# A change to a kernel

A Trainium2 kernel in raw Bass. Each change is traced through the code before it is run; then its result is given, and at the end why.

## The inputs

The reference program's inputs, by name, type and shape:

~~~text
x: float32 [100000, 64]
src: int32 [25000]
dst: int32 [25000]
edge_attr_32: float32 [25000, 32]
edge_attr_8: float32 [25000, 8]
edge_type_16: int32 [25000]
edge_weight1: float32 [25000, 1]
L0_gnn_W_src: float32 [64, 64]
L0_gnn_b_src: float32 [64]
L0_gnn_W_tgt: float32 [64, 64]
L0_gnn_b_tgt: float32 [64]
L0_gnn_W_edge: float32 [64, 8]
L0_gnn_b_edge: float32 [64]
L0_gnn_W1: float32 [64, 192]
L0_gnn_b1: float32 [64]
L0_gnn_W2: float32 [32, 64]
L0_gnn_b2: float32 [32]
L0_gnn_W3: float32 [1, 32]
L0_gnn_b3: float32 [1]
L1_gnn_W_out: float32 [64, 64]
L1_gnn_b_out: float32 [64]
L1_gnn_attn_w: float32 [128]
L1_gnn_res_W: float32 [64, 64]
L1_gnn_res_b: float32 [64]
L2_gnn_W_msg_w: float32 [96, 64]
L2_gnn_W_msg_b: float32 [64]
L2_gnn_W_apply_w: float32 [128, 64]
L2_gnn_W_apply_b: float32 [64]
L3_gnn_weight: float32 [16, 64, 64]
~~~

## The kernel

This version passes the check below. Parts that the changes do not touch are left out, as marked.

~~~python
from contextlib import ExitStack
import concourse.bass as bass
from concourse import mybir
F32 = mybir.dt.float32
BF16 = mybir.dt.bfloat16
I32 = mybir.dt.int32
ALU = mybir.AluOpType
ACT = mybir.ActivationFunctionType
AX = mybir.AxisListType
N, E, F, P = 100000, 25000, 64, 128
REL = 16
CW = 512
CH = -(-E // (2 * CW))
SLOTS = CH * 2 * CW
TILES = SLOTS // P
TPC = TILES // CH
RP = TILES // 2
NB = 4 * CH
NPAD = NB * 2 * CW
EPS = 1e-5
SLOPE = 0.01
NO_ROW = 1 << 20
NEG = -1.0e30
assert NPAD >= N and CH % 2 == 1
NODES = {"l0": (0, 27), "l1a": (27, 62), "l1b": (62, NB + 3)}
COLUMN = [n % 4 * 2 + n // 4 for n in range(TPC)]
LAST_TILES = [s for n, s in enumerate(COLUMN) if (CH - 1) * 2 * CW + n * P < E]
LOOK = [(0, 1, 2), (3, 4, 5), (6, 7)]
PIECES = ["eye", "cen", "w_src", "w_tgt", "w_srcT", "w1aT", "w1bT", "w1cT", "w2T", "w3rep",
          "res_wT", "w_outT", "w_tgtI", "attn_rep", "msg1", "app1", "app2", "w_edge", "msg2"]
COLS = ["b_src", "b_tgt", "b_edge", "b1", "b2", "b3", "res_b", "b_out", "msg_b", "app_b",
        "attn1_0", "attn1_1", "attn2_0", "attn2_1"]
ROWS = 16 * TPC
LN = {f"{what}{who}": 1 for what in ("sq", "ss", "sd", "rs") for who in "DS"}
BOTH = {"scan": 2, "carry": 2, "msg": 1, "cD": 1, "cS": 1, "D": 1, "S": 1, **LN}
STAGES = ["l0", "l1a", "l1b", "l2", "l3"]
COUNT = {
# ... lines 38 to 52 left out
RINGS = {"rows": 4, "rowsD": 4, "attr": 2, "stream": 2, "inv": 2, "rel": 2, "tab": 2, "out": 2, "in": 2, "stored": 2}
def chunk(c):
    return 0 <= c < CH
def block(i):
    return 0 <= i < NB
def nodes(stage, t, steps):
    lo, hi = NODES[stage]
    return range(lo + (hi - lo) * t // steps, lo + (hi - lo) * (t + 1) // steps)
def build(nc, x, xT, dst_col, nxt_col, src_col, src_run, dst_run, base_col, place, attr8T, attr32T,
          rel_flat, weight_col, wpack, cpack, relpack, out):
    with ExitStack() as ctx:
        def sb(name, shape, dt=F32):
            return ctx.enter_context(nc.sbuf_tensor(name, shape, dt))
        sems = {}
        def sem(name):
            if name not in sems:
                sems[name] = ctx.enter_context(nc.semaphore(name))
            return sems[name]
        def ring_of(stage, what):
            return 1 if stage == "a" and what == "out" else RINGS.get(what, 1)
        def signal(name, c):
            stage, _, what = name.partition("_")
            ring = ring_of(stage, what)
            own = f"a_{what}" if stage == "a" else what
            assert what in COUNT[stage], name
            return sem(own if ring == 1 else f"{own}{c % ring}")
        def done(name, c, part=None):
            if c < 0 or part == 0 and c == 0:
                return sem("consts"), 1
            stage, _, what = name.partition("_")
            ring, per = ring_of(stage, what), COUNT[stage][what]
            earlier = STAGES[:STAGES.index(stage)] if stage in STAGES else []
            before = sum(COUNT[s].get(what, 0) * len(range(c % ring, CH, ring)) for s in earlier)
            return signal(name, c), before + per * (c // ring) + (per if part is None else part)
        dtab = [nc.dram_tensor(f"dtab{l}", (SLOTS, F), F32, kind="Internal").ap() for l in (1, 2, 3)]
        keep_flat = nc.dram_tensor("keep_flat", (SLOTS,), F32, kind="Internal").ap()
        inv_flat = nc.dram_tensor("inv_flat", (SLOTS,), F32, kind="Internal").ap()
        attn_flat = nc.dram_tensor("attn_flat", (SLOTS,), F32, kind="Internal").ap()
        S = sb("S", [P, CH * CW])
        D = sb("D", [P, CH * CW])
        dstc = sb("dstc", [P, TILES], I32)
        srcc = sb("srcc", [P, TILES], I32)
        nxtc = sb("nxtc", [P, TILES], I32)
        qcol = sb("qcol", [P, TILES], I32)
        outc = sb("outc", [P, TILES], I32)
        wcol = sb("wcol", [P, TILES])
        key = sb("key", [P, TILES])
        spot = sb("spot", [P, TILES])
# ... lines 101 to 115 left out
        NT = sb("NT", [P, 13, CW])
        EB = sb("EB", [P, 12, CW])
# ... lines 118 to 122 left out
        rowbuf = sb("rowbuf", [1, 4, TILES + 2])
        ends = sb("ends", [RP, 4, 2])
        first = sb("first", [RP, 2])
        table = sb("table", [RP, 2, P + 1])
        base = sb("base", [RP, 2])
        placec = sb("placec", [P, P])
        near = sb("near", [RP, 3, 3 * P], I32)
        step = sb("step", [RP, 2, 2, 3 * P])
        bank = [ctx.enter_context(nc.psum_tensor(f"bank{i}", [P, CW], F32)) for i in range(8)]
        def W(name, k=P, m=P):
            return w[0:k, PIECES.index(name), 0:m]
        def col(name, m=P):
            return cols[0:m, COLS.index(name):COLS.index(name) + 1]
        A1, B1, M0, M1, WOC = (folded[:, i, :] for i in range(5))
        eye = W("eye")
        cen = W("cen")
        def rows64(t):
            return t.rearrange("p (s f) -> p s f", f=F)
        def bcast8(t):
            return t.rearrange("p (s o) -> p s o", o=1).broadcast_to([P, 8, F])
        def cs(c):
            return bass.ds(c * CW, CW)
        def tc(c):
            return bass.ds(c * TPC, TPC)
        def quarter(t, j):
            return t[:, j * P:(j + 1) * P]
        def chunk_rows(t, c, s):
            return t[:, c * CW + s * F:c * CW + (s + 1) * F]
        def half_row(flat, c, h):
            return flat[bass.ds(c * 2 * CW + h * CW, CW)].rearrange("(o n) -> o n", o=1).broadcast_to([F, CW])
# ... lines 153 to 162 left out
        junk = EB[:, 11, :]
# ... lines 164 to 169 left out
        def rt(i):
            return EB[0:RP, i, 0:2 * P].rearrange("p (g n) -> p g n", g=2)
        block_ = ctx.enter_context(nc.Block())
        @block_.sync
        def _(sp):
            sp.dma_start(dstc[:, :], dst_col).then_inc(sem("dstc_in"), 16)
            sp.dma_start(srcc[:, :], src_col).then_inc(sem("srcc_in"), 16)
            sp.dma_start(w[:, :, :], wpack.rearrange("p (n m) -> p n m", m=P)).then_inc(sem("weights_in"), 16)
            sp.dma_start(cols[:, :], cpack).then_inc(sem("weights_in"), 16)
            sp.dma_start(relw[:, :, :], relpack[:, 0:REL // 2 * F].rearrange("p (k m) -> p k m", m=F)
                         ).then_inc(sem("weights_in"), 16)
            sp.dma_start(relid[:, :], relpack[:, REL // 2 * F:]).then_inc(sem("weights_in"), 16)
            for i, at in enumerate((P, P + 1, P + 2, 1, 2)):
                sp.dma_start(rt(7 + i).bitcast(I32),
                             dst_run[at:at + SLOTS].rearrange("(g p n) -> p g n", g=2, n=P)
                             ).then_inc(sem("runs_in"), 16)
            sp.dma_start(base[:, :], base_col).then_inc(sem("runs_in"), 16)
            sp.dma_start(placec[:, :], place.rearrange("(o n) -> o n", o=1).broadcast_to([P, P])
                         ).then_inc(sem("runs_in"), 16)
            sp.dma_start(nxtc[:, :], nxt_col).then_inc(sem("index_in"), 16)
            sp.dma_start(wcol[:, :], weight_col).then_inc(sem("index_in"), 16)
            def node_load(i):
                if block(i):
                    sp.wait_ge(*done("a_c0", i - 2))
                    sp.dma_start(node_in[i % 2], xT[:, cs(i)]).then_inc(signal("a_in", i), 16)
            def node_store(i):
                if block(i):
                    sp.wait_ge(*done("a_out", i))
                    sp.dma_start(out[bass.ds(i * 1024, 1024), :].rearrange("(p s) f -> p (s f)", p=P),
                                 node_out[i % 2]).then_inc(signal("a_stored", i), 16)
            def node_io(i):
                node_load(i + 1)
                node_store(i - 3)
            def attr_in(c):
                if chunk(c):
                    sp.wait_ge(*done("l0_z1", c - 2))
                    sp.dma_start(attr[0:16, c % 2, :], attr8T[:, cs(c)]).then_inc(signal("l0_attr", c), 16)
            def near_in(c, g):
                if chunk(c):
                    sp.wait_ge(*done("l0_step", c - 1, g + 1))
                    n = len(LOOK[g]) * P
                    sp.dma_start(near[:, g, 0:n],
                                 src_run[bass.ds(c * 2 * CW + LOOK[g][0] * P, n)].rearrange("(o n) -> o n", o=1)
                                 .broadcast_to([RP, n])).then_inc(signal("l0_near", c), 16)
            def keep_in(stage, c):
                if chunk(c):
                    sp.wait_ge(*done(f"{stage}_scan", c - 2))
                    for h in range(2):
                        sp.dma_start(stream[h * F:(h + 1) * F, 0, c % 2, :], half_row(keep_flat, c, h)
                                     ).then_inc(signal(f"{stage}_stream", c), 16)
            node_load(0)
            attr_in(0)
            for g in range(len(LOOK)):
                near_in(0, g)
            sp.wait_ge(sem("keep_run"), 1)
            sp.dma_start(keep_flat.rearrange("(g p n) -> p g n", g=2, n=P), runs[:, 0, :, :]
                         ).then_inc(sem("flat_out"), 16)
            sp.wait_ge(sem("flat_out"), 16)
            keep_in("l0", 0)
# ... lines 229 to 249 left out
            def attn_in(c):
                if chunk(c):
                    sp.wait_ge(*done("l1b_msg", c - 2))
                    for h in range(2):
                        sp.dma_start(stream[h * F:(h + 1) * F, 1, c % 2, :], half_row(attn_flat, c, h)
                                     ).then_inc(signal("l1b_stream", c), 16)
# ... lines 256 to 262 left out
            def inv_in(c):
                if chunk(c):
                    sp.wait_ge(*done("l2_msg", c - 2))
                    sp.dma_start(attr[:, c % 2, :], attr32T[:, cs(c)]).then_inc(signal("l2_attr", c), 16)
                    for h in range(2):
                        sp.dma_start(stream[h * F:(h + 1) * F, 1, c % 2, :], half_row(inv_flat, c, h)
                                     ).then_inc(signal("l2_inv", c), 16)
# ... lines 270 to 273 left out
            def rel_half(c, h):
                v = rel_flat[bass.ds(c * 2 * CW + h * CW, CW)].rearrange("(o n) -> o n", o=1)
                return v.broadcast_to([P, CW])
            def rel_in(c):
                if chunk(c):
                    sp.wait_ge(*done("l3_mask", c - 2))
                    sp.dma_start(stream[:, 1, c % 2, :].bitcast(I32), rel_half(c, 0)).then_inc(signal("l3_rel", c), 16)
                    sp.dma_start(relB[c % 2].bitcast(I32), rel_half(c, 1)).then_inc(signal("l3_rel", c), 16)
            sp.wait_ge(*done("l2_msg", CH - 1))
            sp.wait_ge(*done("l2_scan", CH - 1))
# ... lines 284 to 289 left out
            for c in (CH - 2, CH - 1):
                sp.wait_ge(*done("l3_out", c))
        @block_.gpsimd
        def _(pool):
            last_node, last_row = (pool.to_reg(v) for v in (N - 1, SLOTS - 1))
            pool.memset(token[:, :], 0.0).then_inc(sem("turn"), 1)
            pool.memset(D[:, cs(CH - 1)], 0.0).then_inc(sem("pads"), 1)
            pool.memset(S[:, cs(CH - 1)], 0.0).then_inc(sem("pads"), 1)
            pool.memset(ones_b[:, :], 1.0).then_inc(sem("consts"), 1)
            pool.memset(one[:, :], 1.0).then_inc(sem("consts"), 1)
            pool.memset(epsc[:, 0:1], EPS).then_inc(sem("consts"), 1)
            pool.memset(epsc[:, 1:2], EPS * EPS).then_inc(sem("consts"), 1)
            pool.memset(brow[:, :, :], 0.0).then_inc(sem("consts"), 1)
            pool.memset(carry[:, :], 0.0).then_inc(sem("consts"), 1)
            turns = [1]
            def carry_waits():
                pool.wait_ge(sem("turn"), turns[0])
                pool.tensor_tensor(token[:, 0:1], token[:, 1:2], token[:, 2:3], ALU.add).then_inc(sem("turn"), 1)
                turns[0] += 1
            def tiles_of(c):
                return LAST_TILES if c == CH - 1 else range(TPC)
            def share(c):
                return ROWS // len(tiles_of(c))
            def gather(rows, dest, source, bound, index, c):
                for s in tiles_of(c):
                    pool.indirect_dma_start(
                        chunk_rows(dest, c, s), None, source,
                        bass.IndirectOffsetOnAxis(ap=index[:, c * TPC + s:c * TPC + s + 1], axis=0),
                        bounds_check=bound, oob_is_err=False).then_inc(signal(rows, c), share(c))
            pool.wait_ge(sem("pads"), 2)
            pool.wait_ge(sem("dstc_in"), 16)
            pool.wait_ge(sem("srcc_in"), 16)
            for c in range(CH):
                pool.wait_ge(*done("l0_rowsD", c - 4))
# ... lines 324 to 327 left out
            def layer(stage, prev, l, index):
                for c in range(CH - 2, CH):
                    pool.wait_ge(*done(f"{prev}_tab", c))
                pool.wait_ge(*done(f"{prev}_S", CH - 1))
                for c in range(CH):
                    pool.wait_ge(*done(f"{stage}_rows", c - 4))
                    carry_waits()
                    gather(f"{stage}_rows", S, dtab[l - 1], last_row, qcol, c)
                    yield c
# ... lines 337 to 339 left out
            def node_scale(i):
                if block(i - 3):
                    i -= 3
                    pool.wait_ge(*done("a_rs2", i))
                    pool.wait_ge(*done("a_out", i - 1))
                    pool.tensor_tensor(rows64(node_out[i % 2]), rows64(node_out[i % 2]), bcast8(asmall[:, 2, 2, :]),
                                       ALU.mult).then_inc(signal("a_out", i), 1)
# ... lines 347 to 357 left out
            def final_scatter(c):
                pool.wait_ge(*done("l3_D", c))
                carry_waits()
                for s in tiles_of(c):
                    pool.indirect_dma_start(
                        out[:, :], bass.IndirectOffsetOnAxis(ap=outc[:, c * TPC + s:c * TPC + s + 1], axis=0),
                        dn[c % 2][:, s * F:(s + 1) * F], None,
                        bounds_check=last_node, oob_is_err=False).then_inc(signal("l3_out", c), share(c))
# ... lines 366 to 371 left out
                final_scatter(c)
        @block_.tensor
        def _(pe):
            pe.wait_ge(sem("weights_in"), 64)
            pe.wait_ge(sem("consts"), 6)
            pe.wait_ge(sem("eye_plus"), 2)
            fold = bank[6]
            pe.matmul(fold[:, 0:128], W("w_src"), W("w1aT"), start=True, stop=True)
            pe.matmul(fold[:, 128:256], W("w_tgt"), W("w1bT"), start=True, stop=True)
            pe.matmul(fold[:, 256:384], W("w_tgtI"), cen, start=True, stop=True)
            pe.matmul(fold[:, 384:512], W("res_wT"), cen, start=True, stop=True).then_inc(sem("fold"), 1)
            f2 = bank[7]
            pe.matmul(f2[:, 0:128], W("w_outT"), cen, start=True, stop=True)
# ... lines 385 to 398 left out
            def two_level(loc, last, off):
# ... lines 400 to 402 left out
                for g in range(2):
                    mm = pe.matmul(bank[7][0:1, g * RP:(g + 1) * RP], loc[:, g, last:last + 1],
                                   eye[0:RP, 0:RP], start=True, stop=True)
                mm.then_inc(sem("tl_row"), 1)
                pe.wait_ge(sem("tl_carry"), n + 1)
                for g in range(2):
# ... lines 409 to 412 left out
            def static_rows():
                pe.wait_ge(sem("ends_static"), 3)
                for q in range(3):
                    if q:
                        pe.wait_ge(sem("static_row"), q)
                    for g in range(2):
                        mm = pe.matmul(bank[7][0:1, g * RP:(g + 1) * RP], ends[:, q, g:g + 1],
                                       eye[0:RP, 0:RP], start=True, stop=True)
                    mm.then_inc(sem("static_T"), 1)
                pe.wait_ge(sem("static_row"), 3)
            def tile_product(dest, terms, bias):
                if bias is not None:
                    pe.matmul(dest[:, :], ones_b[:, :], brow[:, bias, :], start=True, stop=True)
                for j in range(4):
                    for n, (rows, weight) in enumerate(terms):
                        mm = pe.matmul(quarter(dest, j), quarter(rows, j), weight,
                                       start=bias is None and n == 0, stop=True, skip_group_check=True)
                return mm
            def turn(dest, rows):
                for j in range(4):
                    mm = pe.transpose(quarter(dest, j), quarter(rows, j), eye)
                return mm
            def node_first(i):
                if block(i - 1):
                    pe.wait_ge(*done("a_x1", i - 1))
                    pe.wait_ge(*done("a_x1T", i - 2))
                    turn(bank[2], node_x1).then_inc(signal("a_T1", i - 1), 1)
                if block(i - 3):
                    pe.wait_ge(*done("a_r", i - 3))
                    tile_product(bank[3], [(node_r, cen)], None).then_inc(signal("a_c2", i - 3), 1)
                if block(i):
                    pe.wait_ge(*done("a_in", i))
                    pe.wait_ge(*done("a_x1", i - 1))
                    tile_product(bank[0], [(node_in[i % 2], M0)], 0).then_inc(signal("a_c0", i), 1)
# ... lines 447 to 459 left out
            def node_step(i):
                node_first(i)
                node_second(i)
            pe.wait_ge(sem("fold_used"), 7)
            pe.wait_ge(sem("brow"), 3)
            pe.wait_ge(sem("table"), 1)
            def look(c, g):
                pe.wait_ge(*done("l0_step", c, g + 1))
                at = (c * len(LOOK) + g) % 2
                for n in range(len(LOOK[g])):
                    for half in range(2):
                        mm = pe.matmul(bank[4][:, n * (P + 1):(n + 1) * (P + 1)],
                                       step[:, at, half, n * P:(n + 1) * P], table[:, half, :],
                                       start=half == 0, stop=half == 1, skip_group_check=True)
                mm.then_inc(signal("l0_row", c), 1)
            for t in range(CH + 2):
                f, m, b = t, t - 1, t - 2
# ... lines 477 to 609 left out
            def l3_centre(c):
                pe.wait_ge(*done("l3_rD", c))
                pe.wait_ge(*done("l3_addD", c - 1))
                tile_product(bank[0], [(rL, cen)], None).then_inc(signal("l3_cD", c), 1)
            def l3_turn(c):
                pe.wait_ge(*done("l3_xw", c))
                pe.wait_ge(*done("l3_xAB", c - 1))
                for h in range(2):
                    for j in range(4):
                        mm = pe.transpose(quarter(bank[4 + h], j), quarter(xw2, 2 * j + h), eye)
                    mm.then_inc(signal("l3_T", c), 1)
# ... lines 621 to 640 left out
        def _(act):
            act.wait_ge(sem("consts"), 6)
            def deviation(dest, ss, final):
                scale = (1.0 + EPS) / F if final else 1.0 / F
                return act.activation(dest, ss, ACT.Sqrt, bias=epsc[:, 1:2] if final else epsc[:, 0:1],
                                      scale=scale)
            def node_square(i, layer):
                what, sq, ss = (f"a_{n}" for n in (("c0", "c1", "c2s")[layer], f"sq{layer}", f"ss{layer}"))
                if block(i):
                    act.wait_ge(*done(what, i))
                    act.wait_ge(*done(ss, i - 1))
                    act.activation(node_sq[layer], node_out[i % 2] if layer == 2 else bank[layer][:, :], ACT.Square
                                   ).then_inc(signal(sq, i), 1)
            def node_deviation(i, layer):
                if block(i):
                    act.wait_ge(*done(f"a_ss{layer}", i))
                    act.wait_ge(*done(f"a_rs{layer}", i - 1))
                    deviation(asmall[:, layer, 1, :], asmall[:, layer, 0, :], layer == 2
                              ).then_inc(signal(f"a_sd{layer}", i), 1)
            def node_first(i):
                if block(i - 1):
                    act.wait_ge(*done("a_T1", i - 1))
                    act.wait_ge(*done("a_c1", i - 2))
                    act.activation(node_x1T, bank[2][:, :], ACT.Copy).then_inc(signal("a_x1T", i - 1), 1)
                node_square(i - 3, 2)
                node_square(i, 0)
            def node_second(i):
                if block(i - 2):
                    act.wait_ge(*done("a_T2", i - 2))
                    act.wait_ge(*done("a_y", i - 3))
                    act.activation(node_x2T, bank[3][:, :], ACT.Copy).then_inc(signal("a_x2T", i - 2), 1)
                node_deviation(i - 3, 2)
                node_deviation(i, 0)
            def node_third(i):
                node_square(i - 1, 1)
                if block(i - 2):
                    act.wait_ge(*done("a_y", i - 2))
                    act.wait_ge(*done("a_c2", i - 3))
                    act.activation(node_r, bank[3][:, :], ACT.Relu, bias=col("app_b")).then_inc(signal("a_r", i - 2), 1)
                node_deviation(i - 1, 1)
            def node_step(i):
                node_first(i)
                node_second(i)
                node_third(i)
            def ln_square(stage, who, rows, dest, after, c):
                act.wait_ge(*done(after, c))
                act.wait_ge(*done(f"{stage}_ss{who}", c - 1))
                act.activation(dest, rows, ACT.Square).then_inc(signal(f"{stage}_sq{who}", c), 1)
            def ln_dev(stage, who, c):
                act.wait_ge(*done(f"{stage}_ss{who}", c))
                act.wait_ge(*done(f"{stage}_rs{who}", c - 1))
                i = "DS".index(who)
                deviation(small[:, i, 1, :], small[:, i, 0, :], False).then_inc(signal(f"{stage}_sd{who}", c), 1)
            def store_tab(stage, l, c, rows):
                act.wait_ge(*done(f"{stage}_D", c))
                act.dma_start(dtab[l - 1][bass.ds(c * 1024, 1024), :].rearrange("(p s) f -> p (s f)", p=P),
                              rows).then_inc(signal(f"{stage}_tab", c), 16)
            def turn_D(stage, c, turned):
                act.wait_ge(*done(f"{stage}_T2", c))
                act.activation(D[:, cs(c)], turned[:, :], ACT.Copy).then_inc(signal(f"{stage}_DT", c), 1)
            act.wait_ge(sem("weights_in"), 64)
            act.wait_ge(sem("fold_used"), 7)
            act.wait_ge(sem("table"), 1)
            for t in range(CH + 2):
                f, m, b = t, t - 1, t - 2
                ns = nodes("l0", t, CH + 2)
                if chunk(m):
# ... lines 708 to 713 left out
                if chunk(f):
                    act.wait_ge(*done("l0_TD", f))
                    act.activation(D[:, cs(f)], bank[4][:, :], ACT.Copy).then_inc(signal("l0_D0", f), 1)
                    act.wait_ge(*done("l0_T", f))
                    act.wait_ge(*done("l0_xs", f - 2))
                    act.activation(xsT[f % 2], bank[5][:, :], ACT.Copy).then_inc(signal("l0_xsT", f), 1)
                if chunk(b):
                    ln_square("l0", "D", bank[7][:, :], sqD, "l0_cD", b)
# ... lines 722 to 795 left out
            for t in range(CH + 2):
# ... lines 797 to 803 left out
                if chunk(f):
                    for h in range(2):
                        act.wait_ge(*done("l3_T", f, h + 1))
                        act.wait_ge(*done("l3_mask", f - 1))
                        act.activation(xAB[h], bank[4 + h][:, :], ACT.Copy).then_inc(signal("l3_xAB", f), 1)
        @block_.vector
        def _(dve):
            dve.wait_ge(sem("weights_in"), 64)
            dve.tensor_tensor(W("w_tgtI"), W("w_tgt"), eye, ALU.add).then_inc(sem("eye_plus"), 1)
            dve.tensor_tensor(W("res_wT"), W("res_wT"), eye, ALU.add).then_inc(sem("eye_plus"), 1)
            dve.wait_ge(sem("runs_in"), 112)
            prev, own, after, own_lag, after_lag = (rt(7 + i).bitcast(I32) for i in range(5))
            keep, cont, rep, pen = (runs[:, i, :, :] for i in range(4))
            lag_rep = rt(4)
            dve.tensor_tensor(keep, own, prev, ALU.is_equal).then_inc(sem("keep_run"), 1)
            dve.tensor_tensor(cont, own, after, ALU.is_equal).then_inc(sem("flags"), 1)
            dve.tensor_tensor(lag_rep, own_lag, after_lag, ALU.not_equal).then_inc(sem("flags"), 1)
            dve.tensor_copy(first[:, :], own[:, :, 0:1].rearrange("p g o -> p (g o)")).then_inc(sem("flags"), 1)
            dve.wait_ge(sem("keep_run"), 1)
            dve.tensor_scalar(pen, keep, -NEG, NEG, ALU.mult, ALU.add).then_inc(sem("flags"), 1)
            dve.wait_ge(sem("flags"), 4)
            dve.tensor_scalar(rep, cont, -1.0, 1.0, ALU.mult, ALU.add).then_inc(sem("flags"), 1)
            dve.scalar_tensor_tensor(rt(5), own_lag, 1.0, lag_rep, ALU.add, ALU.mult).then_inc(sem("flags"), 1)
            dve.wait_ge(sem("flags"), 6)
            dve.scalar_tensor_tensor(rt(6), own, 1.0, rep, ALU.add, ALU.mult).then_inc(sem("flags"), 1)
            for q, a in enumerate((keep, cont, pen)):
                dve.tensor_reduce(ends[:, q, :], a, AX.X, ALU.min).then_inc(sem("ends_static"), 1)
            dve.wait_ge(sem("flags"), 7)
            dve.tensor_copy(table[:, :, P:P + 1], base[:, :].rearrange("p (g o) -> p g o", o=1))
            dve.tensor_tensor(table[:, :, 0:P], rt(6), rt(5), ALU.subtract).then_inc(sem("table"), 1)
            dve.wait_ge(sem("srcc_in"), 16)
            dve.tensor_scalar(key[:, :], srcc[:, :], 1.0, None, ALU.add).then_inc(sem("key"), 1)
            dve.wait_ge(sem("fold"), 3)
            dve.tensor_copy(folded[:, 0:4, :], bank[6][:, :].rearrange("p (n m) -> p n m", n=4)
                            ).then_inc(sem("fold_used"), 1)
            dve.tensor_copy(WOC, bank[7][:, 0:128]).then_inc(sem("fold_used"), 1)
            dve.tensor_copy(edge1[:, :], bank[7][0:16, 128:256]).then_inc(sem("fold_used"), 1)
            dve.tensor_copy(attn_w[:, :], bank[7][:, 256:260]).then_inc(sem("fold_used"), 1)
            dve.tensor_tensor(fcol[:, 0:1], bank[7][:, 260:261], col("b1"), ALU.add).then_inc(sem("fold_used"), 1)
            dve.tensor_tensor(fcol[:, 1:2], bank[7][:, 261:262], col("app_b"), ALU.add).then_inc(sem("fold_used"), 1)
            dve.tensor_copy(fcol[:, 2:3], bank[7][:, 262:263]).then_inc(sem("fold_used"), 1)
            full = msg[:, 0:3 * P].rearrange("p (n m) -> p n m", n=3)
            dve.wait_ge(sem("consts"), 6)
            dve.wait_ge(sem("table"), 1)
            dve.tensor_copy(full, bank[5][:, 0:3 * P].rearrange("p (n m) -> p n m", n=3)).then_inc(sem("bias_rows"), 1)
            dve.wait_ge(sem("bias_rows"), 1)
            dve.tensor_tensor(full[:, 2, :], full[:, 2, :], full[:, 1, :], ALU.add).then_inc(sem("bias_rows"), 1)
            for part in range(3):
                r0 = 32 * part
# ... lines 853 to 856 left out
                if part < 2:
# ... lines 858 to 860 left out
                    dve.wait_ge(sem("brow"), part + 1)
                    dve.tensor_tensor(full, full, parts_b, ALU.subtract).then_inc(sem("bias_rows"), 1)
            fl = agg[:, 0:TILES]
            dve.wait_ge(sem("dstc_in"), 16)
# ... lines 865 to 873 left out
                def way(t):
                    return t[:, ::-1] if reverse else t[:, :]
# ... lines 876 to 894 left out
            def last_to_run(dest, rows, tmp):
                lasts[0] += 1
                dve.tensor_tensor(tmp, rows, rep, ALU.mult).then_inc(sem("rep_only"), 1)
                dve.wait_ge(sem("rep_only"), lasts[0])
                two_level(dest, cont, tmp, ALU.mult, ALU.add, 0.0, 1, True)
            def ln_apply(dest, rows, rs):
                return dve.tensor_tensor(rows64(dest), rows64(rows), bcast8(rs), ALU.mult)
            def node_sum(i, layer):
                if block(i):
                    dve.wait_ge(*done(f"a_sq{layer}", i))
                    dve.tensor_reduce(asmall[:, layer, 0, :], rows64(node_sq[layer]), AX.X, ALU.add
                                      ).then_inc(signal(f"a_ss{layer}", i), 1)
            def node_inverse(i, layer):
                dve.wait_ge(*done(f"a_sd{layer}", i))
                dve.reciprocal(asmall[:, layer, 2, :], asmall[:, layer, 1, :]).then_inc(signal(f"a_rs{layer}", i), 1)
                dve.wait_ge(*done(f"a_rs{layer}", i))
            def node_first(i):
                if block(i - 3):
                    i -= 3
                    dve.wait_ge(*done("a_c2", i))
                    dve.wait_ge(*done("a_stored", i - 2))
                    dve.tensor_tensor(node_out[i % 2], bank[3][:, :], node_x2[i % 2], ALU.add
                                      ).then_inc(signal("a_c2s", i), 1)
            def node_second(i, scaled_here=True):
                node_sum(i - 3, 2)
                node_sum(i, 0)
                if block(i - 3):
                    if not scaled_here:
                        dve.wait_ge(*done("a_out", i - 4))
                    node_inverse(i - 3, 2)
                if block(i):
                    node_inverse(i, 0)
                    dve.wait_ge(*done("a_T1", i - 1))
                    ln_apply(node_x1, bank[0][:, :], asmall[:, 0, 2, :]).then_inc(signal("a_x1", i), 1)
            def node_third(i, scaled_here=True):
                if block(i - 3) and scaled_here:
                    ln_apply(node_out[(i - 3) % 2], node_out[(i - 3) % 2], asmall[:, 2, 2, :]
                             ).then_inc(signal("a_out", i - 3), 1)
                node_sum(i - 1, 1)
                if block(i - 1):
                    node_inverse(i - 1, 1)
                    dve.wait_ge(*done("a_c2s", i - 3))
                    ln_apply(node_x2[(i - 1) % 2], bank[1][:, :], asmall[:, 1, 2, :]).then_inc(signal("a_x2", i - 1), 1)
            def node_step(i, scaled_here=True):
                node_first(i)
                node_second(i, scaled_here)
                node_third(i, scaled_here)
            def count_edges():
                for q in range(3):
                    dve.wait_ge(sem("static_T"), q + 1)
                    dve.tensor_copy(rowbuf[0:1, q, 0:TILES], bank[7][0:1, 0:TILES]).then_inc(sem("static_row"), 1)
                dve.wait_ge(sem("static_row"), 3)
                dve.memset(rt(5), 1.0).then_inc(sem("unit"), 1)
                dve.wait_ge(sem("unit"), 1)
                two_level(rt(4), keep, rt(5), ALU.mult, ALU.add, 0.0, 0, False)
                last_to_run(rt(6), rt(4), rt(5))
                dve.reciprocal(rt(7), rt(6)).then_inc(sem("inv_run"), 1)
            def ln_reduce(stage, who, rows, c):
                i = "DS".index(who)
                dve.wait_ge(*done(f"{stage}_sq{who}", c))
                dve.tensor_reduce(small[:, i, 0, :], rows64(rows), AX.X, ALU.add
                                  ).then_inc(signal(f"{stage}_ss{who}", c), 1)
            def ln_inverse(stage, who, c):
                i = "DS".index(who)
                dve.wait_ge(*done(f"{stage}_sd{who}", c))
                dve.reciprocal(small[:, i, 2, :], small[:, i, 1, :]).then_inc(signal(f"{stage}_rs{who}", c), 1)
                dve.wait_ge(*done(f"{stage}_rs{who}", c))
            def scan_half(stage, c, sums, data, h):
                a, z, o = h * F, (h + 1) * F, (1 - h) * F
                dve.wait_ge(*done(f"{stage}_carry", c, h))
                dve.tensor_tensor_scan(sums[a:z, :], stream[a:z, 0, c % 2, :], data[a:z, :],
                                       carry[a:z, :], ALU.mult, ALU.add).then_inc(signal(f"{stage}_scan", c), 1)
                dve.wait_ge(*done(f"{stage}_scan", c, h + 1))
                dve.tensor_copy(carry[o:o + F, :], sums[a:z, CW - 1:CW]).then_inc(signal(f"{stage}_carry", c), 1)
            def steps(c, g):
                n = len(LOOK[g]) * P
                at = (c * len(LOOK) + g) % 2
                dve.wait_ge(*done("l0_near", c))
                for half in range(2):
                    dv = dve.tensor_scalar(step[:, at, half, 0:n], near[:, g, 0:n], first[:, half:half + 1], None,
                                           ALU.is_ge)
                dv.then_inc(signal("l0_step", c), 1)
            def match(c, g):
                dve.wait_ge(*done("l0_row", c, g + 1))
                for n, run in enumerate(LOOK[g]):
                    at = c * TPC + COLUMN[run]
                    dve.scalar_tensor_tensor(quarter(junk, n), bank[4][:, n * (P + 1):n * (P + 1) + P], key[:, at:at + 1],
                                             placec[:, :], ALU.is_equal, ALU.mult, accum_out=spot[:, at:at + 1]
                                             ).then_inc(signal("l0_match", c), 1)
                dve.wait_ge(*done("l0_match", c, LOOK[g][-1] + 1))
                for n, run in enumerate(LOOK[g]):
                    at = c * TPC + COLUMN[run]
                    dv = dve.scalar_tensor_tensor(qcol[:, at:at + 1], spot[:, at:at + 1], float(NO_ROW),
                                                  bank[4][:, n * (P + 1) + P:(n + 1) * (P + 1)], ALU.add, ALU.add)
                dv.then_inc(signal("l0_look", c), 1)
            dve.wait_ge(sem("brow"), 3)
            dve.wait_ge(sem("key"), 1)
            dve.wait_ge(sem("nm_flags"), 2)
            dve.wait_ge(sem("flags"), 7)
            for t in range(CH + 2):
                f, m, b = t, t - 1, t - 2
                ns = nodes("l0", t, CH + 2)
                for i in ns:
# ... lines 998 to 1128 left out
            def weigh(c):
                dve.wait_ge(*done("l3_rows", c))
                dve.wait_ge(*done("l3_T", c - 1))
                dve.tensor_tensor(xw2.rearrange("p (s d f) -> p s d f", d=2, f=F),
                                  rows64(S[:, cs(c)]).rearrange("p s (o f) -> p s o f", o=1
                                                                ).broadcast_to([P, TPC, 2, F]),
                                  wcol[:, tc(c)].rearrange("p (s o d) -> p s o d", o=1, d=1
                                                           ).broadcast_to([P, TPC, 2, F]),
                                  ALU.mult).then_inc(signal("l3_xw", c), 1)
# ... lines 1138 to 1184 left out
def kernel(**inputs):
# ... lines 1186 to 1190 left out
    x, src, dst = g["x"], g["src"], g["dst"]
    H = F
    def pad_slots(a, fill):
        o = np.full((SLOTS,) + a.shape[1:], fill, a.dtype)
        o[:E] = a
        return o
    def node_cols(a):
        return np.ascontiguousarray(a.reshape(CH, 2, 4, P).transpose(3, 0, 2, 1).reshape(P, TILES))
    def feature_major(a):
        f = a.shape[1]
        return np.ascontiguousarray(a.reshape(CH, 2, CW, f).transpose(1, 3, 0, 2).reshape(2 * f, CH * CW))
    dst_p = pad_slots(dst, N)
    nxt = np.append(dst_p[1:], np.array([-1], dst.dtype))
    run_ = np.concatenate([np.full(P + 1, -1, dst.dtype), dst_p, np.array([-1], dst.dtype)])
    base = (np.arange(CH)[:, None] * 1024 + np.array(COLUMN)[None, :]).reshape(-1)
    xp = np.zeros((NPAD, F), x.dtype)
    xp[:N] = x
    xT = np.ascontiguousarray(xp.reshape(NB, P, 4, 2, F).transpose(3, 4, 0, 2, 1).reshape(P, NB * CW))
    def bd(a):
        k, m = a.shape
        o = np.zeros((P, P), np.float32)
        o[:k, :m] = a
        o[k:2 * k, m:2 * m] = a
        return o
# ... lines 1215 to 1234 left out
    def st(v):
        o = np.zeros((P,), np.float32)
        o[:2 * len(v)] = np.concatenate([v, v])
        return o
# ... lines 1239 to 1246 left out
    }
    cpack = np.ascontiguousarray(np.stack([column[n] for n in COLS], 1))
    rw = g["L3_gnn_weight"].reshape(REL // 2, 2 * F, F).transpose(1, 0, 2).reshape(P, -1)
    relid = (2 * np.arange(REL // 2)[None, :] + (np.arange(P)[:, None] >= F)).astype(np.float32)
    arrays = {
        "x": x,
        "xT": xT,
        "dst_col": node_cols(dst_p), "nxt_col": node_cols(nxt), "src_col": node_cols(pad_slots(src, 0)),
        "src_run": pad_slots(src, 0), "dst_run": run_,
        "base_col": np.diff(base, prepend=0).astype(np.float32).reshape(2, RP).T,
        "place": (np.arange(P) * TPC - NO_ROW).astype(np.float32),
        "attr8T": feature_major(pad_slots(g["edge_attr_8"], 0)),
        "attr32T": feature_major(pad_slots(g["edge_attr_32"], 0)),
        "rel_flat": pad_slots(g["edge_type_16"], 0),
        "weight_col": node_cols(pad_slots(g["edge_weight1"][:, 0], 0)),
        "wpack": wpack, "cpack": cpack, "relpack": np.concatenate([rw, relid], 1),
    }
    arrays = {k: np.ascontiguousarray(v) for k, v in arrays.items()}
    nc = bacc.Bacc("TRN2", target_bir_lowering=False, num_devices=1)
    aps = [nc.dram_tensor(f"in_{k}", v.shape, mb.dt.from_np(v.dtype), kind="ExternalInput").ap()
           for k, v in arrays.items()]
    o = nc.dram_tensor("out_0", (NPAD, F), F32, kind="ExternalOutput").ap()
# ... lines 1269 to 1272 left out
~~~

## The check

Each version is built for the chip and then run in the instruction-level simulator with its race detector on. The run must end, and the outputs must be finite and agree with the reference within bounds. A version can fail by a data race, a semaphore race, a deadlock, NaN or inf, wrong values, a read of memory that it has not written, or a refusal by the build. The simulator fills memory that was never written with NaN and refuses most reads of bytes that still belong to an earlier tile. The race detector takes semaphore waits and drains, with what follows from them, as order. Queue order serves between TensorE's matmuls and transposes, except in the row-tile case below; on another engine it does not order a compute instruction's write after an earlier compute instruction's read, whatever the distance. It also counts as data races, when nothing orders them, two engines on one PSUM bank and 32-partition quadrant, reads included; two matmuls from different row tiles of one tiling mode into one bank and quadrant; and two Pool instructions in which different Q7 cores both read or both write the same 16 partitions, the cores being counted from each operand's start partition. A wait on an engine's compute instruction covers its earlier compute instructions. Most reads of SBUF or PSUM bytes last written under another tensor's name are refused, padding included.

## Change 1, to the kernel above

~~~diff
--- before.py
+++ after.py
@@ -58,7 +58,7 @@
 def nodes(stage, t, steps):
     lo, hi = NODES[stage]
     return range(lo + (hi - lo) * t // steps, lo + (hi - lo) * (t + 1) // steps)
-def build(nc, x, xT, dst_col, nxt_col, src_col, src_run, dst_run, base_col, place, attr8T, attr32T,
+def build(nc, x, xmap_in, xT, dst_col, nxt_col, src_col, row_col, dst_run, attr8T, attr32T,
           rel_flat, weight_col, wpack, cpack, relpack, out):
     with ExitStack() as ctx:
         def sb(name, shape, dt=F32):
@@ -88,6 +88,7 @@
         keep_flat = nc.dram_tensor("keep_flat", (SLOTS,), F32, kind="Internal").ap()
         inv_flat = nc.dram_tensor("inv_flat", (SLOTS,), F32, kind="Internal").ap()
         attn_flat = nc.dram_tensor("attn_flat", (SLOTS,), F32, kind="Internal").ap()
+        src_flat = nc.dram_tensor("src_flat", (SLOTS,), F32, kind="Internal").ap()
         S = sb("S", [P, CH * CW])
         D = sb("D", [P, CH * CW])
         dstc = sb("dstc", [P, TILES], I32)
@@ -126,7 +127,9 @@
         table = sb("table", [RP, 2, P + 1])
         base = sb("base", [RP, 2])
         placec = sb("placec", [P, P])
-        near = sb("near", [RP, 3, 3 * P], I32)
+        near = sb("near", [RP, 3, 3 * P])
+        tile_no = sb("tile_no", [RP, 2], I32)
+        headed = sb("headed", [RP, 2, 2])
         step = sb("step", [RP, 2, 2, 3 * P])
         bank = [ctx.enter_context(nc.psum_tensor(f"bank{i}", [P, CW], F32)) for i in range(8)]
         def W(name, k=P, m=P):
@@ -179,13 +182,15 @@
             sp.dma_start(relw[:, :, :], relpack[:, 0:REL // 2 * F].rearrange("p (k m) -> p k m", m=F)
                          ).then_inc(sem("weights_in"), 16)
             sp.dma_start(relid[:, :], relpack[:, REL // 2 * F:]).then_inc(sem("weights_in"), 16)
-            for i, at in enumerate((P, P + 1, P + 2, 1, 2)):
+            for i in range(3):
                 sp.dma_start(rt(7 + i).bitcast(I32),
-                             dst_run[at:at + SLOTS].rearrange("(g p n) -> p g n", g=2, n=P)
+                             dst_run[i:i + SLOTS].rearrange("(g p n) -> p g n", g=2, n=P)
                              ).then_inc(sem("runs_in"), 16)
-            sp.dma_start(base[:, :], base_col).then_inc(sem("runs_in"), 16)
-            sp.dma_start(placec[:, :], place.rearrange("(o n) -> o n", o=1).broadcast_to([P, P])
-                         ).then_inc(sem("runs_in"), 16)
+            sp.wait_ge(sem("no_lag"), 2)
+            for i in range(2):
+                lag = dst_run[1 + i:1 + i + SLOTS - P].rearrange("(t n) -> t n", n=P)
+                sp.dma_start(rt(10 + i)[1:RP, 0, :].bitcast(I32), lag[0:RP - 1, :]).then_inc(sem("runs_in"), 16)
+                sp.dma_start(rt(10 + i)[:, 1, :].bitcast(I32), lag[RP - 1:, :]).then_inc(sem("runs_in"), 16)
             sp.dma_start(nxtc[:, :], nxt_col).then_inc(sem("index_in"), 16)
             sp.dma_start(wcol[:, :], weight_col).then_inc(sem("index_in"), 16)
             def node_load(i):
@@ -209,7 +214,7 @@
                     sp.wait_ge(*done("l0_step", c - 1, g + 1))
                     n = len(LOOK[g]) * P
                     sp.dma_start(near[:, g, 0:n],
-                                 src_run[bass.ds(c * 2 * CW + LOOK[g][0] * P, n)].rearrange("(o n) -> o n", o=1)
+                                 src_flat[bass.ds(c * 2 * CW + LOOK[g][0] * P, n)].rearrange("(o n) -> o n", o=1)
                                  .broadcast_to([RP, n])).then_inc(signal("l0_near", c), 16)
             def keep_in(stage, c):
                 if chunk(c):
@@ -219,6 +224,9 @@
                                      ).then_inc(signal(f"{stage}_stream", c), 16)
             node_load(0)
             attr_in(0)
+            sp.wait_ge(sem("src_runs"), 1)
+            sp.dma_start(src_flat.rearrange("(g p n) -> p g n", g=2, n=P), rt(4)).then_inc(sem("src_out"), 16)
+            sp.wait_ge(sem("src_out"), 16)
             for g in range(len(LOOK)):
                 near_in(0, g)
             sp.wait_ge(sem("keep_run"), 1)
@@ -293,6 +301,11 @@
         def _(pool):
             last_node, last_row = (pool.to_reg(v) for v in (N - 1, SLOTS - 1))
             pool.memset(token[:, :], 0.0).then_inc(sem("turn"), 1)
+            for i in range(2):
+                pool.memset(rt(10 + i)[0:1, 0, :].bitcast(I32), -1).then_inc(sem("no_lag"), 1)
+            pool.iota(tile_no[:, :], [[RP, 2]], base=0, channel_multiplier=1).then_inc(sem("iota"), 1)
+            pool.iota(quarter(junk, 3).bitcast(I32), [[TPC, P]], base=-NO_ROW, channel_multiplier=0
+                      ).then_inc(sem("iota"), 1)
             pool.memset(D[:, cs(CH - 1)], 0.0).then_inc(sem("pads"), 1)
             pool.memset(S[:, cs(CH - 1)], 0.0).then_inc(sem("pads"), 1)
             pool.memset(ones_b[:, :], 1.0).then_inc(sem("consts"), 1)
@@ -375,6 +388,10 @@
             pe.wait_ge(sem("weights_in"), 64)
             pe.wait_ge(sem("consts"), 6)
             pe.wait_ge(sem("eye_plus"), 2)
+            pe.wait_ge(sem("key"), 1)
+            for g in range(2):
+                mm = pe.transpose(bank[4][0:RP, g * P:(g + 1) * P], spot[:, g * RP:(g + 1) * RP], eye)
+            mm.then_inc(sem("src_T"), 1)
             fold = bank[6]
             pe.matmul(fold[:, 0:128], W("w_src"), W("w1aT"), start=True, stop=True)
             pe.matmul(fold[:, 128:256], W("w_tgt"), W("w1bT"), start=True, stop=True)
@@ -463,6 +480,8 @@
             pe.wait_ge(sem("fold_used"), 7)
             pe.wait_ge(sem("brow"), 3)
             pe.wait_ge(sem("table"), 1)
+            pe.wait_ge(sem("base"), 6)
+            pe.wait_ge(sem("src_runs"), 1)
             def look(c, g):
                 pe.wait_ge(*done("l0_step", c, g + 1))
                 at = (c * len(LOOK) + g) % 2
@@ -698,6 +717,9 @@
             def turn_D(stage, c, turned):
                 act.wait_ge(*done(f"{stage}_T2", c))
                 act.activation(D[:, cs(c)], turned[:, :], ACT.Copy).then_inc(signal(f"{stage}_DT", c), 1)
+            act.wait_ge(sem("src_T"), 1)
+            act.activation(rt(4), bank[4][0:RP, 0:2 * P].rearrange("p (g n) -> p g n", g=2), ACT.Copy
+                           ).then_inc(sem("src_runs"), 1)
             act.wait_ge(sem("weights_in"), 64)
             act.wait_ge(sem("fold_used"), 7)
             act.wait_ge(sem("table"), 1)
@@ -808,13 +830,17 @@
                         act.activation(xAB[h], bank[4 + h][:, :], ACT.Copy).then_inc(signal("l3_xAB", f), 1)
         @block_.vector
         def _(dve):
+            dve.wait_ge(sem("srcc_in"), 16)
+            dve.tensor_copy(spot[:, :], srcc[:, :]).then_inc(sem("key"), 1)
+            dve.wait_ge(sem("key"), 1)
+            dve.tensor_scalar(key[:, :], spot[:, :], 1.0, None, ALU.add).then_inc(sem("key"), 1)
             dve.wait_ge(sem("weights_in"), 64)
             dve.tensor_tensor(W("w_tgtI"), W("w_tgt"), eye, ALU.add).then_inc(sem("eye_plus"), 1)
             dve.tensor_tensor(W("res_wT"), W("res_wT"), eye, ALU.add).then_inc(sem("eye_plus"), 1)
             dve.wait_ge(sem("runs_in"), 112)
             prev, own, after, own_lag, after_lag = (rt(7 + i).bitcast(I32) for i in range(5))
             keep, cont, rep, pen = (runs[:, i, :, :] for i in range(4))
-            lag_rep = rt(4)
+            lag_rep = rt(2)
             dve.tensor_tensor(keep, own, prev, ALU.is_equal).then_inc(sem("keep_run"), 1)
             dve.tensor_tensor(cont, own, after, ALU.is_equal).then_inc(sem("flags"), 1)
             dve.tensor_tensor(lag_rep, own_lag, after_lag, ALU.not_equal).then_inc(sem("flags"), 1)
@@ -829,10 +855,20 @@
             for q, a in enumerate((keep, cont, pen)):
                 dve.tensor_reduce(ends[:, q, :], a, AX.X, ALU.min).then_inc(sem("ends_static"), 1)
             dve.wait_ge(sem("flags"), 7)
-            dve.tensor_copy(table[:, :, P:P + 1], base[:, :].rearrange("p (g o) -> p g o", o=1))
             dve.tensor_tensor(table[:, :, 0:P], rt(6), rt(5), ALU.subtract).then_inc(sem("table"), 1)
-            dve.wait_ge(sem("srcc_in"), 16)
-            dve.tensor_scalar(key[:, :], srcc[:, :], 1.0, None, ALU.add).then_inc(sem("key"), 1)
+            dve.wait_ge(sem("iota"), 2)
+            dve.tensor_copy(placec[:, :], quarter(junk, 3).bitcast(I32)).then_inc(sem("base"), 1)
+            dve.tensor_scalar(tile_no[:, :], tile_no[:, :], TPC - 1, None, ALU.bitwise_and).then_inc(sem("base"), 1)
+            dve.wait_ge(sem("base"), 2)
+            dve.tensor_scalar(headed[:, 0, :], tile_no[:, :], 4.0, -7.0, ALU.is_equal, ALU.mult).then_inc(sem("base"), 1)
+            dve.tensor_scalar(headed[:, 1, :], tile_no[:, :], 0.0, 1015.0, ALU.is_equal, ALU.mult
+                              ).then_inc(sem("base"), 1)
+            dve.wait_ge(sem("base"), 4)
+            dve.scalar_tensor_tensor(table[:, :, P:P + 1], headed[:, 0, :].rearrange("p (g o) -> p g o", o=1), 2.0,
+                                     headed[:, 1, :].rearrange("p (g o) -> p g o", o=1), ALU.add, ALU.add
+                                     ).then_inc(sem("base"), 1)
+            dve.wait_ge(sem("base"), 5)
+            dve.memset(table[0:1, 0, P:P + 1], 0.0).then_inc(sem("base"), 1)
             dve.wait_ge(sem("fold"), 3)
             dve.tensor_copy(folded[:, 0:4, :], bank[6][:, :].rearrange("p (n m) -> p n m", n=4)
                             ).then_inc(sem("fold_used"), 1)
@@ -976,19 +1012,20 @@
                 dv.then_inc(signal("l0_step", c), 1)
             def match(c, g):
                 dve.wait_ge(*done("l0_row", c, g + 1))
-                for n, run in enumerate(LOOK[g]):
-                    at = c * TPC + COLUMN[run]
+                for n, s in enumerate(LOOK[g]):
+                    at = c * TPC + s
                     dve.scalar_tensor_tensor(quarter(junk, n), bank[4][:, n * (P + 1):n * (P + 1) + P], key[:, at:at + 1],
                                              placec[:, :], ALU.is_equal, ALU.mult, accum_out=spot[:, at:at + 1]
                                              ).then_inc(signal("l0_match", c), 1)
                 dve.wait_ge(*done("l0_match", c, LOOK[g][-1] + 1))
-                for n, run in enumerate(LOOK[g]):
-                    at = c * TPC + COLUMN[run]
+                for n, s in enumerate(LOOK[g]):
+                    at = c * TPC + s
                     dv = dve.scalar_tensor_tensor(qcol[:, at:at + 1], spot[:, at:at + 1], float(NO_ROW),
                                                   bank[4][:, n * (P + 1) + P:(n + 1) * (P + 1)], ALU.add, ALU.add)
                 dv.then_inc(signal("l0_look", c), 1)
             dve.wait_ge(sem("brow"), 3)
-            dve.wait_ge(sem("key"), 1)
+            dve.wait_ge(sem("key"), 2)
+            dve.wait_ge(sem("base"), 6)
             dve.wait_ge(sem("nm_flags"), 2)
             dve.wait_ge(sem("flags"), 7)
             for t in range(CH + 2):
@@ -1201,8 +1238,10 @@
         return np.ascontiguousarray(a.reshape(CH, 2, CW, f).transpose(1, 3, 0, 2).reshape(2 * f, CH * CW))
     dst_p = pad_slots(dst, N)
     nxt = np.append(dst_p[1:], np.array([-1], dst.dtype))
-    run_ = np.concatenate([np.full(P + 1, -1, dst.dtype), dst_p, np.array([-1], dst.dtype)])
-    base = (np.arange(CH)[:, None] * 1024 + np.array(COLUMN)[None, :]).reshape(-1)
+    run_ = np.concatenate([np.array([-1], dst.dtype), dst_p, np.array([-1], dst.dtype)])
+    rows = node_cols(np.arange(SLOTS)) * 0 + (
+        (np.arange(CH)[None, :, None] * P + np.arange(P)[:, None, None]) * TPC
+        + np.arange(TPC)[None, None, :]).reshape(P, TILES)
     xp = np.zeros((NPAD, F), x.dtype)
     xp[:N] = x
     xT = np.ascontiguousarray(xp.reshape(NB, P, 4, 2, F).transpose(3, 4, 0, 2, 1).reshape(P, NB * CW))
@@ -1250,11 +1289,10 @@
     relid = (2 * np.arange(REL // 2)[None, :] + (np.arange(P)[:, None] >= F)).astype(np.float32)
     arrays = {
         "x": x,
+        "xmap_in": np.concatenate([x, np.full((N, 1), NO_ROW, x.dtype)], 1),
         "xT": xT,
         "dst_col": node_cols(dst_p), "nxt_col": node_cols(nxt), "src_col": node_cols(pad_slots(src, 0)),
-        "src_run": pad_slots(src, 0), "dst_run": run_,
-        "base_col": np.diff(base, prepend=0).astype(np.float32).reshape(2, RP).T,
-        "place": (np.arange(P) * TPC - NO_ROW).astype(np.float32),
+        "row_col": rows.astype(np.float32), "dst_run": run_,
         "attr8T": feature_major(pad_slots(g["edge_attr_8"], 0)),
         "attr32T": feature_major(pad_slots(g["edge_attr_32"], 0)),
         "rel_flat": pad_slots(g["edge_type_16"], 0),
~~~

### Trace

1. The hunks in order.
 - `build` signature: drops `src_run`, `base_col`, `place`; adds `xmap_in`, `row_col`.
 - New DRAM `src_flat`. `near` becomes F32. New SBUF `tile_no` [100,2] and `headed` [100,2,2].
 - Sync: three run loads, then `no_lag` 2, then four partial lag loads. `near_in` reads `src_flat`; `rt(4)` is stored to it under `src_runs` and `src_out`.
 - Pool: two memsets in `rt(10)`, `rt(11)`; two iotas into `tile_no` and quarter 3 of `junk`.
 - PE: two transposes of `spot` into bank 4; waits on `base` 6 and `src_runs`.
 - ACT: copies bank 4 to `rt(4)`.
 - DVE: `spot` and `key` first; `lag_rep` moves to `rt(2)`; `placec` and the last table column are computed.
 - `match` indexes columns directly. Host arrays follow.

2. Constants: CH = 25, SLOTS = 25600, TILES = 200, TPC = 8, RP = 100. Does `runs_in` still reach 112? Three run loads plus 2 × 2 lag loads make 7, and 7 × 16 = 112. The DVE wait is met only by all seven.

3. Do the lag loads carry the right tiles? `run_` now has one leading -1, so `own` (i = 1) starts at dst[0]. `lag` for i = 0 is `dst_run[1:25473]`, 199 tiles. Tiles 0..98 go to partitions 1..99 of g = 0, and tiles 99..198 to g = 1, so tile t receives dst tile t-1, as the old offset 1 gave. Tile 0 gets -1 from the memsets. Its last `after_lag` was dst[0] and is now -1, but `own_lag` + 1 is 0 there, so the product is 0 either way. The memsets touch partition 0, g = 0 only, which no DMA writes. Sync waits `no_lag` 2 before issuing the lag DMAs, so the `runs_in` wait also orders the memsets before the DVE reads. Closed.

4. Does the iota in `quarter(junk, 3)` collide with `rt(11)`? Both lie in EB slot 11; `rt(11)` covers columns 0..255 and the quarter 384..511. `match` uses quarters 0 to 2 of `junk`. The `placec` copy waits `iota` 2, and its values are 8n - 2^20, equal to the removed `place`. All new Pool operands start at partition 0, so each core keeps its own 16 partitions.

5. The last table column. `tile_no` = 100g + p, masked with 7, gives tile mod 8; iota and output are I32. `headed[:,0]` is -7 where that is 4, `headed[:,1]` is 1015 where it is 0, and the sum adds 2. Old differences of c·1024 + [0,2,4,6,1,3,5,7]: 2, 2, 2, -5, 2, 2, 2, then 1024 - 7 = 1017. New: 2, -5 at 4, 1017 at 0; tile 0 is overwritten with 0. Equal.

6. `base` increments: `placec` 1, mask 2, wait 2, `headed` 3 and 4, wait 4, sum 5, wait 5, memset 6. All are on DVE and each dependent step waits. The Trainium skill warns that the Vector drain does not make a same-engine read-after-write safe; these waits supply the order. PE waits `base` 6 before `look`, so column P is written before the first matmul with `table`; DVE waits 6 before `match` reads `placec`.

7. `spot` and `key`. DVE waits `srcc_in`, copies I32 to F32 (`key` 1), waits 1, adds 1 into `key` (2). PE waits `key` 1 and weights 64, so `spot` and `eye` are ready. The transposes take [128,100] to [100,128] at columns 0..127 and 128..255 of bank 4: 1 KiB, inside the bank. Node ids below 100000 are exact in fp32. Does `match` overwrite `spot` while PE still reads it? `match` waits `l0_row`, a later PE increment, so the transposes are complete.

8. Bank 4. ACT waits `src_T`, set by the last transpose, and increments `src_runs`. PE waits `src_runs` 1 before the l0 loop, which holds `look` and the `l0_TD` work. Printed PE code in between uses banks 6 and 7; lines 385 to 398 are left out.

9. `src_flat` layout. `rt(4)[p,g,n]` = `spot[n, 100g+p]`, so tile position equals the column number, not the run number. `near_in` loads columns 0-2, 3-5, 6-7, and `match` uses `at = c * TPC + s` with the same s. Chunk 0, g = 1: columns 3, 4, 5. Chunk 24, g = 2: 198, 199. Consistent. F32 to F32 needs no DMA cast, which the Trainium skill restricts to the Pool queue. Sync waits `src_out` 16 before the first `near_in`.

10. EB slot reuse. Is `lag_rep` in `rt(2)` harmed by early users? DVE reads it before flag 6, `table` follows flag 7, and ACT and PE wait `table` before their loops. For `rt(4)`, the ACT write has no earlier accessor now that `lag_rep` has moved. The reader is the `src_flat` DMA, ended by `src_out`. `count_edges` overwrites `rt(4)`; if it runs after any `steps` call, `l0_near` carries the order. Its call site, and any l0 alias of EB slot 4, lie in lines left out. No printed line breaks the order.

11. Deadlock? Sync's first new wait needs only Pool memsets. `src_runs` needs ACT, which needs PE, which needs weights, `consts`, `eye_plus` and `key`; all come from loads already issued, Pool memsets and early DVE work. No cycle.

12. Host order: x, xmap_in, xT, dst_col, nxt_col, src_col, row_col, dst_run, attr8T matches the signature. `xmap_in` and `row_col` are unread inputs. `rows` broadcasts to (128,25,8) and reshapes to [128,200]. SBUF grows by a few dozen bytes.

13. No fault follows from the printed lines. The riskiest access is `rt(4)`: its ACT write is closed by moving `lag_rep` to `rt(2)`, and its DMA read by `sp.wait_ge(sem("src_out"), 16)` with the `l0_near` chain. What remains is a race with an unprinted EB user. The forecast is a pass.

Verdict before the run: it passes the check (chance of passing: 73 in 100).

### Result

The version passed the check. It also gave the right result on a Trainium2 chip.

## Why change 1 passed

A near version failed with a data race:

~~~text
RaceCondition: Single-core race (core 0)
WRITE(EB) without proper synchronization with prior op WRITE(EB) which is Pool instruction #7, but this WRITE is only synchronized with Pool instructions through #4.
Prior Instruction I-1247 :  PL Memset out=[dt.int32@EB_set+5632:[[6144, 1], [1, 128]]] mode=Const constant=4294967295  update:S[no_lag]++1
Current Instruction I-1249 :  PL Iota out=[dt.int32@EB_set+5632:[[6144, 128], [1, 128]]] pattern=[[8, 128]] base=-1048576 channel_multiplier=0  update:S[iota]++1
~~~

From that version to this one:

~~~diff
--- before.py
+++ after.py
@@ -305,5 +305,5 @@
                 pool.memset(rt(10 + i)[0:1, 0, :].bitcast(I32), -1).then_inc(sem("no_lag"), 1)
             pool.iota(tile_no[:, :], [[RP, 2]], base=0, channel_multiplier=1).then_inc(sem("iota"), 1)
-            pool.iota(quarter(junk, 0).bitcast(I32), [[TPC, P]], base=-NO_ROW, channel_multiplier=0
+            pool.iota(quarter(junk, 3).bitcast(I32), [[TPC, P]], base=-NO_ROW, channel_multiplier=0
                       ).then_inc(sem("iota"), 1)
             pool.memset(D[:, cs(CH - 1)], 0.0).then_inc(sem("pads"), 1)
@@ -482,4 +482,5 @@
             pe.wait_ge(sem("table"), 1)
             pe.wait_ge(sem("base"), 6)
+            pe.wait_ge(sem("src_runs"), 1)
             def look(c, g):
                 pe.wait_ge(*done("l0_step", c, g + 1))
@@ -857,5 +858,5 @@
             dve.tensor_tensor(table[:, :, 0:P], rt(6), rt(5), ALU.subtract).then_inc(sem("table"), 1)
             dve.wait_ge(sem("iota"), 2)
-            dve.tensor_copy(placec[:, :], quarter(junk, 0).bitcast(I32)).then_inc(sem("base"), 1)
+            dve.tensor_copy(placec[:, :], quarter(junk, 3).bitcast(I32)).then_inc(sem("base"), 1)
             dve.tensor_scalar(tile_no[:, :], tile_no[:, :], TPC - 1, None, ALU.bitwise_and).then_inc(sem("base"), 1)
             dve.wait_ge(sem("base"), 2)
~~~

The tightest place is EB slot 11, used twice at start-up. `rt(11)` is its columns 0..255 on partitions 0..99. It first takes a Pool memset on partition 0, then lag loads, and DVE reads it as `after_lag`. `junk = EB[:, 11, :]` is the same slot, and the second iota uses one quarter of it. The line that keeps them apart is `pool.iota(quarter(junk, 3).bitcast(I32), ...)`: columns 384..511, with the `placec` copy reading the same quarter after `iota` 2.

The near version used `quarter(junk, 0)`, columns 0..127. Its message names that pair: a memset with constant 4294967295, which is -1, and an iota with base -1048576, both at element offset 5632 = 11 × 512. The iota was synchronized only through Pool instruction #4, the memset being #7. The message shows that the queue did not order these two Pool writes to the same bytes, and no wait or drain stood between them.

By the code, more than that pair was at risk. The lag load into `rt(10 + i)[1:RP, 0, :]` waits `no_lag` 2 and not `iota`, so it too had no order against the iota on partitions 1..99. The same words would have had to hold lag values and `placec` values. No chip run of the near version is shown. The repair also adds `pe.wait_ge(sem("src_runs"), 1)` before the l0 loop; the message says nothing of bank 4, so this run does not show whether that wait was needed.

The trace in hindsight. Step 4 decided the case: it set `rt(11)` at columns 0..255 against 384..511 for the iota, which rules out the overlap the near version had. Recounts agree: 7 × 16 = 112 in step 2; 25472 / 128 = 199 lag tiles in step 3; -7 + 2 = -5 and 1015 + 2 = 1017 in step 5; six `base` increments in step 6; columns 198 and 199 in step 9. Step 13 put the greatest risk on `rt(4)`; the near message shows slot 11 failing. Steps 8 and 10 leaned on left-out lines: the code between the transposes and the l0 loop, the call of `count_edges`, and other users of EB. The pass settles these for the simulator, and the chip gave the right result.

To carry over. When a change adds start-up writes to a scratch slot that has two names, compute the column range under each name and check that no two unordered writes meet, including two writes from the Pool engine itself.
